# A change to a kernel

A Trainium2 kernel in Tile. Each change is traced through the code before it is run; then its result is given, and at the end why.

## The inputs

From the reference program:

~~~python
kernel_name = 'mk_gnn_ffn_d4_gnn_r8_4c58d2'
~~~

The reference program's inputs, by name, type and shape:

~~~text
x: float32 [6250, 256]
src: int32 [100000]
dst: int32 [100000]
edge_attr_64: float32 [100000, 64]
node_vec1: float32 [6250, 1]
L0_gnn_ln_gamma: float32 [256]
L0_gnn_ln_beta: float32 [256]
L0_gnn_Wq: float32 [256, 256]
L0_gnn_bq: float32 [256]
L0_gnn_Wk: float32 [256, 256]
L0_gnn_bk: float32 [256]
L0_gnn_Wv: float32 [256, 256]
L0_gnn_bv: float32 [256]
L0_gnn_Wskip: float32 [256, 256]
L0_gnn_bskip: float32 [256]
L0_ffn_gamma: float32 [256]
L0_ffn_beta: float32 [256]
L0_ffn_Wr: float32 [256, 8]
L0_ffn_br: float32 [8]
L0_ffn_W1: float32 [8, 256, 512]
L0_ffn_b1: float32 [8, 512]
L0_ffn_W2: float32 [8, 512, 256]
L0_ffn_b2: float32 [8, 256]
L1_gnn_w0: float32 [256, 256]
L1_gnn_w1: float32 [256, 256]
L1_ffn_W_gat: float32 [256, 16]
L1_ffn_att_src: float32 [4, 4]
L1_ffn_att_dst: float32 [4, 4]
L1_ffn_b_gat: float32 [16]
L1_ffn_ln_gamma: float32 [16]
L1_ffn_ln_beta: float32 [16]
L1_ffn_W1: float32 [4, 256, 512]
L1_ffn_b1: float32 [4, 512]
L1_ffn_W2: float32 [4, 512, 256]
L1_ffn_b2: float32 [4, 256]
L1_ffn_edge_index: int32 [2, 131072]
L2_gnn_W_self: float32 [256, 256]
L2_gnn_W_func: float32 [256, 256]
L2_gnn_W_att: float32 [1, 576]
L2_ffn_router_w: float32 [8, 256]
L2_ffn_w1: float32 [8, 256, 256]
L2_ffn_b1: float32 [8, 256]
L2_ffn_w2: float32 [8, 256, 256]
L2_ffn_b2: float32 [8, 256]
L3_gnn_weight: float32 [256, 256]
L3_gnn_attn_l: float32 [4, 64]
L3_gnn_attn_r: float32 [4, 64]
L3_ffn_gate_w: float32 [256, 8]
L3_ffn_gate_b: float32 [8]
L3_ffn_w1: float32 [8, 256, 1024]
L3_ffn_b1: float32 [8, 1024]
L3_ffn_w2: float32 [8, 1024, 256]
L3_ffn_b2: float32 [8, 256]
~~~

## The kernel

This version passes the check below. Parts that the changes do not touch are left out, as marked.

~~~python
import math
from contextlib import ExitStack
import concourse.bass as bass
import concourse.tile as tile
from concourse import mybir
from concourse.bass import ds
# ... lines 7 to 12 stand in the diff
PSUM = bass.MemoryType.PSUM
DRAM = bass.MemoryType.DRAM
N = 6250
D = 256
NT = 49
NP = NT * 128
LAST = N - 128 * (NT - 1)
E0 = 100000
E1 = 131072
CH = 256
# ... lines 23 to 25 left out
FAR = 1 << 20
TOKG = [(g * 4, min(4, NT - g * 4)) for g in range((NT + 3) // 4)]
# ... lines 28 to 30 left out
    return bass.AP(tensor=a.tensor, offset=a.offset + off, ap=[[0, 128], [1, n]])
class Kern:
    def __init__(self, tc, ctx, A, out):
        self.tc, self.nc, self.ctx, self.A, self.out = tc, tc.nc, ctx, A, out
        self.keep = ctx.enter_context(tc.tile_pool(name="keep", bufs=1))
        self.dram = ctx.enter_context(tc.tile_pool(name="dram", bufs=1, space=DRAM))
        self.constants()
    def constants(self):
        nc, keep = self.nc, self.keep
        jp = keep.tile([128, 128], I, name="jp")
        nc.gpsimd.iota(jp, pattern=[[1, 128]], base=0, channel_multiplier=-1)
        self.ident = keep.tile([128, 128], F, name="ident")
        nc.vector.tensor_scalar(self.ident, jp, 0.0, None, op0=ALU.is_equal)
        self.identb = keep.tile([128, 128], BF, name="identb")
        nc.vector.tensor_scalar(self.identb, jp, 0.0, None, op0=ALU.is_equal)
        self.before = keep.tile([128, 128], F, name="before")
        nc.vector.tensor_scalar(self.before, jp, 0.0, None, op0=ALU.is_gt)
        self.ones = keep.tile([128, 128], F, name="ones")
        nc.vector.memset(self.ones, 1.0)
        self.iota = keep.tile([128, 128], F, name="iota")
        nc.gpsimd.iota(self.iota, pattern=[[1, 128]], base=0, channel_multiplier=0,
                       allow_small_or_imprecise_dtypes=True)
        self.iotab = keep.tile([128, 128], BF, name="iotab")
# ... lines 54 to 56 left out
    def load_x(self, pool):
        nc, x = self.nc, self.A["x"]
        X = self.X = pool.tile([128, NT, D], F, name="X")
# ... lines 60 to 65 left out
    def rstd(self, pool, mv, name, n=NT):
# ... lines 67 to 77 left out
        mv = pool.tile([128, NT, 2], F, name=name + "mv")
# ... lines 79 to 81 left out
    def norm_stats2(self, pool, work, name):
        mv, rs = self.norm_stats(pool, work, name)
        mv2 = pool.tile([128, NT, 2], F, name=name + "mv2")
        for t in range(NT):
            xn = work.tile([128, D], F, name="xn")
            self.norm(xn, self.X[:, t, :], mv, rs, t)
            self.stats(work, mv2, t, xn)
        return (mv, rs), (mv2, self.rstd(pool, mv2, name + "rs2"))
# ... lines 90 to 92 left out
    def col(self, pool, a, name, n, eng=None):
        t = pool.tile([128, n], F, name=name)
        with self.nc.allow_non_contiguous_dma(reason="a short vector"):
            (eng or self.nc.sync).dma_start(t, a.rearrange("(k p) -> p k", p=128))
        return t
# ... lines 98 to 106 left out
    def bucket_sort(self, ctx, keep, nm, key, oth, E, clamp=None):
        tc, nc = self.tc, self.nc
        parts = 128 if E % 128 == 0 else 125
        C, NCH = E // parts, n_chunks(E)
        NB = NCH * CH // 128
        sl = keep.tile([128, NB, 2], F, name=nm + "sl")
        cb = keep.tile([1, NCH], I, name=nm + "cb")
        used = keep.tile([1, 1], I, name=nm + "us")
        sld = self.dram.tile([128 * NB, 2], F, name=nm + "sld")
        pool = ctx.enter_context(tc.tile_pool(name=nm + "k", bufs=1, side="right"))
        pl = pool.tile([128, C, 2], F, name="pl")
        hi = pool.tile([128, C], F, name="hi")
        base = pool.tile([128, NT], F, name="base")
# ... lines 120 to 126 left out
            ki = wp.tile([128, C], I, name="ki")
            oi = wp.tile([128, C], I, name="oi")
# ... lines 129 to 149 left out
            ni = wp.tile([128, NT], I, name="ni")
            nc.vector.tensor_scalar(ni, pe[:, 64:64 + NT], float(CH - 1), None, op0=ALU.add)
            nc.vector.tensor_scalar(ni, ni, CH.bit_length() - 1, None, op0=ALU.arith_shift_right)
            nf = wp.tile([128, NT], F, name="nf")
# ... lines 154 to 164 left out
            io = wp.tile([NT, NCH], F, name="io")
# ... lines 166 to 176 left out
        return dict(sl=sl, idx=sl.bitcast(I), cb=cb, used=used, NCH=NCH, nm=nm, C=C, pl=pl, hi=hi,
                    base=base, sld=sld)
    def bucket_place(self, ctx, S):
        tc, nc = self.tc, self.nc
        nm, C, pl, hi, base, sl, sld = (S[k] for k in ("nm", "C", "pl", "hi", "base", "sl", "sld"))
        NB = S["NCH"] * CH // 128
        ri = ctx.enter_context(tc.tile_pool(name=nm + "r", bufs=1, side="right")).tile(
            [128, C], I, name="ri")
        with tc.tile_pool(name=nm + "v", bufs=1, side="right") as wp:
            eq = wp.tile([128, C], F, name="eq")
            pos = wp.tile([128, C], F, name="pos")
            cs = wp.tile([128, C], F, name="cs")
            nc.vector.memset(pos, 0.0)
            one = self.ones[:, 0:1].to_broadcast([128, C])
            for b in range(NT):
                nc.vector.tensor_scalar(eq, hi, float(b), None, op0=ALU.is_equal)
                nc.vector.tensor_tensor_scan(cs, one, eq, base[:, b:b + 1],
                                             op0=ALU.mult, op1=ALU.add)
                yield
                nc.vector.tensor_mul(cs, cs, eq)
                nc.vector.tensor_add(pos, pos, cs)
                yield
            nc.vector.tensor_copy(ri, pos)
            nc.vector.tensor_scalar(cs.bitcast(I), ri, 127, None, op0=ALU.bitwise_and)
            nc.vector.tensor_scalar(pos.bitcast(I), ri, 7, None, op0=ALU.arith_shift_right)
            nc.vector.tensor_copy(eq, cs.bitcast(I))
            nc.vector.tensor_copy(cs, pos.bitcast(I))
            nc.vector.scalar_tensor_tensor(eq, eq, float(NB), cs, op0=ALU.mult, op1=ALU.add)
            nc.vector.tensor_scalar(hi, hi, float(NT), float(FAR), op0=ALU.is_ge, op1=ALU.mult)
            nc.vector.tensor_add(ri, eq, hi)
        for c in range(C):
            s = nc.gpsimd.indirect_dma_start(
                out=sld, out_offset=bass.IndirectOffsetOnAxis(ap=ri[:, c:c + 1], axis=0),
                in_=pl[:, c, :], in_offset=None, bounds_check=128 * NB - 1, oob_is_err=False)
            tc.declare_no_dep(s.ins, group=nm + "sc", reason="each edge has a row of its own")
            tc.add_to_no_dep_group(nm + "sc", s.ins)
            if c % 5 in (1, 4):
# ... lines 214 to 219 stand in the diff
        NCH, P = R + NT - 1, 125
        C = E // P
        sl = keep.tile([128, NCH * 2, 3], F, name=nm + "sl")
        cb = keep.tile([1, NCH], I, name=nm + "cb")
        ed = self.dram.tile([R * CH, 3], I, name=nm + "ed")
        with ExitStack() as cx:
            wp = cx.enter_context(tc.tile_pool(name=nm + "w", bufs=1))
            pl = wp.tile([128, C, 3], I, name="pl")
            ki = wp.tile([P, C], I, name="ki")
            oi = wp.tile([P, C], I, name="oi")
            nc.sync.dma_start(ki, key.rearrange("(p c) -> p c", p=P))
            nc.scalar.dma_start(oi, oth.rearrange("(p c) -> p c", p=P))
            nc.vector.tensor_copy(pl[:P, :, 0], oi)
# ... lines 233 to 250 left out
                bp = pp.tile([128, 512], F, name="bp")
# ... lines 252 to 254 left out
        _, v = nc.values_load_multi_w_load_instructions(
            nbad[0:1, 0:1], min_val=0, max_val=E,
            skip_runtime_bounds_check_because="a count of edges")
# ... lines 258 to 263 left out
        with ExitStack() as cx:
            wp = cx.enter_context(tc.tile_pool(name=nm + "x", bufs=1))
            rp = cx.enter_context(tc.tile_pool(name=nm + "y", bufs=2))
# ... lines 267 to 294 left out
                first = rp.tile([128, 1], F, name="first")
# ... lines 296 to 302 left out
                base = rp.tile([128, 1], F, name="base")
# ... lines 304 to 318 left out
        return dict(sl=sl, idx=sl.bitcast(I), cb=cb, NCH=NCH)
    def radix(self, nm, src, dst, E, K, digit):
        tc, nc = self.tc, self.nc
        P = 125
        C = E // P
# ... lines 324 to 363 left out
    def edge_terms(self, out):
        tc, nc, A = self.tc, self.nc, self.A
        C, n = E0 // 125, 50
        ea = A["edge_attr_64"].rearrange("(p c) j -> p c j", p=125)
        with tc.tile_pool(name="ea", bufs=2) as ep:
# ... lines 369 to 376 left out
    def gather(self, out, table, idx):
        return self.nc.gpsimd.indirect_dma_start(
            out=out, out_offset=None, in_=table,
            in_offset=bass.IndirectOffsetOnAxis(ap=idx, axis=0))
    def buckets(self, S, c, group=8):
# ... lines 382 to 387 left out
    def seg_softmax(self, ctx, S, H, VW, width, table, scores, acc, nm, voff=0, beside=()):
        tc, nc = self.tc, self.nc
        gp = ctx.enter_context(tc.tile_pool(name="gat", bufs=4))
        wp = ctx.enter_context(tc.tile_pool(name="att", bufs=2))
        sp = ctx.enter_context(tc.tile_pool(name="atts", bufs=4))
# ... lines 393 to 397 left out
            row = gp.tile([128, 2, width], F, name="row")
# ... lines 399 to 435 left out
        self.nc.vector.tensor_scalar(mb, self.iota, S["sl"][:, 2 * c + k, 1:2], NEG,
                                     op0=ALU.not_equal, op1=ALU.mult)
# ... lines 438 to 444 left out
    def stage1(self, S, other):
        tc, nc, A = self.tc, self.nc, self.A
# ... lines 447 to 449 left out
        with ExitStack() as big:
# ... lines 451 to 468 left out
                    hT = wp.tile([128, 2, 512], F, name="hT")
# ... lines 470 to 479 left out
                        kp = pp.tile([128, 2, 512], F, name="kp")
# ... lines 481 to 496 left out
            bp = big.enter_context(tc.tile_pool(name="s1", bufs=1, side="right"))
            acc = bp.tile([128, NT, 4, 65], F, name="acc")
            nm = bp.tile([128, NT, 4], F, name="nm")
            nc.gpsimd.memset(acc, 0.0)
            nc.gpsimd.memset(nm, FLOOR)
            with ExitStack() as cx:
# ... lines 503 to 514 left out
                    P = ps.tile([128, 2, 2, 2, 128], F, name="P")
# ... lines 516 to 531 left out
                steps = self.bucket_place(cx, other)
# ... lines 533 to 537 left out
            X = self.load_x(self.ctx.enter_context(tc.tile_pool(name="x", bufs=1)))
            with ExitStack() as cx:
                mp = cx.enter_context(tc.tile_pool(name="s1e", bufs=1))
                wp = cx.enter_context(tc.tile_pool(name="s1ew", bufs=3))
                rl = self.divisor(mp, acc[:, :, :, 64], "rl")
                mv, rs = self.norm_stats(mp, wp, "s1b")
                for t in range(NT):
# ... lines 545 to 547 left out
                    nc.vector.tensor_mul(u, acc[:, t, :, :64],
                                         rl[:, t, :].unsqueeze(2).to_broadcast([128, 4, 64]))
                    uf = u.rearrange("p h c -> p (h c)")
                    nc.vector.tensor_add(uf, uf, sk)
                    xn = wp.tile([128, D], F, name="xn")
# ... lines 553 to 561 stand in the diff
            with ExitStack() as cx:
                mp = cx.enter_context(tc.tile_pool(name="s3st", bufs=1))
                wp = cx.enter_context(tc.tile_pool(name="s3w", bufs=3))
                pp = cx.enter_context(tc.tile_pool(name="s3p", bufs=2, space=PSUM))
                W = self.kxm(mp, "W01", [A["L1_gnn_w0"], A["L1_gnn_w1"]])
                mv, rs = self.norm_stats(mp, wp, "s3")
                for t in range(NT):
                    hT = self.norm_T(wp, pp, mv, rs, t)
# ... lines 570 to 595 stand in the diff
    def norm_T(self, wp, pp, mv, rs, t, xn=None):
        nc = self.nc
        if xn is None:
            xn = wp.tile([128, D], F, name="xn")
        self.norm(xn, self.X[:, t, :], mv, rs, t)
        tps = pp.tile([128, 2, 128], F, name="tps")
        for k in range(2):
            nc.tensor.transpose(tps[:, k, :], xn[:, k * 128:(k + 1) * 128], self.ident)
        hT = wp.tile([128, 2, 128], F, name="hT")
        nc.scalar.activation(hT, tps, AF.Copy)
        return hT
    def norm_cols(self, wp, pp, out, t0, n, norms, affine=None, residual=False,
                  store=None):
        nc, X = self.nc, self.X
        tps = pp.tile([128, 2, 512], F, name="tps4", bufs=1)
        for i in range(n):
            t = t0 + i
            xn = wp.tile([128, D], F, name="xn")
            self.norm(xn, X[:, t, :], *norms[0], t)
            for mr in norms[1:]:
                self.norm(xn, xn, *mr, t)
            for k in range(2):
                nc.tensor.transpose(tps[:, k, i * 128:(i + 1) * 128],
                                    xn[:, k * 128:(k + 1) * 128], self.ident)
            if residual:
                nc.vector.tensor_add(X[:, t, :], X[:, t, :], xn)
            if store is not None:
                nc.sync.dma_start(store[t * 128:(t + 1) * 128, :], xn)
        for k in range(2):
            if affine is None:
                nc.scalar.activation(out[:, k], tps[:, k, :n * 128], AF.Copy)
            else:
                nc.scalar.activation(out[:, k], tps[:, k, :n * 128], AF.Identity,
                                     scale=affine[0][:, k:k + 1], bias=affine[1][:, k:k + 1])
    def logits(self, mp, pp, xT, w, E, bias=None):
        nc = self.nc
        wt = self.kxm(mp, "wg", [w])
        L = mp.tile([128, NT, E], F, name="L")
        lp = pp.tile([128, 512], F, name="lp", bufs=1)
        lv = lp[:, :NT * E].rearrange("p (t e) -> p t e", e=E)
        for t in range(NT):
            for k in range(2):
                nc.tensor.matmul(lv[:, t, :], xT[:, k, t * 128:(t + 1) * 128], wt[:, k, :],
                                 start=(k == 0), stop=(k == 1))
        if bias is None:
            nc.vector.tensor_copy(L, lv)
        else:
            bt = mp.tile([128, E], F, name="bg")
            nc.scalar.dma_start(bt, row_bc(bias, E))
            nc.vector.tensor_add(L, lv, bt.unsqueeze(1).to_broadcast([128, NT, E]))
        return L
# ... lines 647 to 669 left out
    def gates(self, mp, L, E, soft):
        nc = self.nc
        m1, o1 = self.top(mp, L, E, "t1")
        nc.vector.scalar_tensor_tensor(L, o1, NEG, L, op0=ALU.mult, op1=ALU.add)
        m2, o2 = self.top(mp, L, E, "t2")
        s = mp.tile([128, NT], F, name="gsum")
        if soft:
            nc.vector.tensor_sub(m2, m2, m1)
            nc.scalar.activation(m2, m2, AF.Exp)
            nc.vector.memset(m1, 1.0)
        nc.vector.tensor_add(s, m1, m2)
        if not soft:
            nc.vector.tensor_scalar(s, s, 1e-12, None, op0=ALU.max)
        nc.vector.reciprocal(s, s)
# ... lines 684 to 695 stand in the diff
        r = mp.tile([n, 128], F, name="b1r")
        nc.scalar.dma_start(r, b.rearrange("e (k p) -> (e k) p", p=128))
        bp = pp.tile([128, 512], F, name="lp", bufs=1)
        nc.tensor.transpose(bp[:, :n], r, self.ident[:n, :n])
# ... lines 700 to 757 stand in the diff
        at = [bp.tile([128, NT], I, name="at%d" % j) for j in range(2)]
        tok = bp.tile([128, R], I, name="tok")
        eb = bp.tile([1, NS], I, name="eb")
        with ExitStack() as cx:
            mp = cx.enter_context(tc.tile_pool(name="slm", bufs=1))
            wp = cx.enter_context(tc.tile_pool(name="slw", bufs=2))
            pp = cx.enter_context(tc.tile_pool(name="slp", bufs=1, space=PSUM))
            wide = [128, NT, E]
            oh = mp.tile(wide, F, name="ohs")
            nc.vector.tensor_add(oh, ones[0], ones[1])
            ohf = oh.rearrange("p t e -> p (t e)")
            inn = pp.tile([128, 512], F, name="inn")
            nc.tensor.matmul(inn[:, :NT * E], self.before, ohf, start=True, stop=True)
            tot = pp.tile([128, 512], F, name="tots")
            nc.tensor.matmul(tot[:, :NT * E], self.ones, ohf, start=True, stop=True)
            cnt = mp.tile([128, E, NT], F, name="cnts")
# ... lines 774 to 776 left out
            ni = mp.tile([128, E], I, name="nis")
# ... lines 778 to 822 left out
                ol = wp.tile([128, 128, G], BF, name="ol")
                nc.vector.tensor_tensor(ol, io, spread(lane, 128), ALU.is_equal)
                orr = wp.tile([128, 2, R, G], BF, name="orr")
# ... lines 826 to 835 left out
    def routed(self, xd, ones, shares, E, H, W, b2, affine=None):
        tc, nc, X = self.tc, self.nc, self.X
        KH = H // 128
        NS = (2 * NP + E * (CH - 1)) // CH
        O2, O3 = 2 * H, 2 * H + KH * D
        yd = self.dram.tile([NS * CH, D], F, name="yd%d_%d" % (E, H))
        with ExitStack() as big:
            bp = big.enter_context(tc.tile_pool(name="rt", bufs=1))
            at, tok, eb = self.slots2(bp, ones, E, NS)
            with ExitStack() as cx:
# ... lines 846 to 849 left out
                def second(c, hT, w, bb):
                    y = wp.tile([128, 2, D], F, name="yr")
                    for i in range(2):
                        yp = pp.tile([128, D], F, name="yp")
                        for k in range(KH):
                            nc.tensor.matmul(yp, hT[:, k, i * 128:(i + 1) * 128],
                                             w[:, O2 + k * D:O2 + (k + 1) * D],
                                             start=(k == 0), stop=(k == KH - 1))
                        nc.vector.tensor_add(y[:, i], yp, bb)
                    nc.sync.dma_start(yd[c * CH:(c + 1) * CH, :].rearrange("(i p) d -> p i d", p=128), y)
                held = None
                for c in range(NS):
# ... lines 862 to 869 left out
                    bb = ww.tile([128, D], F, name="br")
# ... lines 871 to 881 left out
                    else:
                        for k in range(2):
                            nc.scalar.activation(xe[:, k], tps[:, k], AF.Identity,
                                                 scale=affine[0][:, k:k + 1],
                                                 bias=affine[1][:, k:k + 1])
                    hT = wp.tile([128, KH, CH], F, name="hr")
                    for m in range(KH):
                        hp = pp.tile([128, CH], F, name="hp")
                        for k in range(2):
                            nc.tensor.matmul(hp, w[:, k * H + m * 128:k * H + (m + 1) * 128],
                                             xe[:, k], start=(k == 0), stop=(k == 1))
                        nc.scalar.activation(hT[:, m], hp, AF.Gelu, bias=w[:, O3 + m:O3 + m + 1])
                    if held is not None:
                        second(*held)
                    held = (c, hT, w, bb)
                second(*held)
            with ExitStack() as cx:
                wp = cx.enter_context(tc.tile_pool(name="rtc", bufs=6))
                for t in range(NT):
                    for j in range(2):
                        y = wp.tile([128, D], F, name="yc%d" % j)
# ... lines 903 to 928 stand in the diff
        def scores(c, row, b, wp, sp):
            dd = sp.tile([128, 2 * H], F, name="dd")
            nc.vector.tensor_copy(dd, DD[:, ds(b, 1), :].rearrange("p o h -> p (o h)"))
            s = source(c, row, sp)
            P = ps.tile([128, H, 2, 128], F, name="P")
            mb = [self.mask(sp, S, c, k) for k in range(2)]
            for h0 in range(0, H, nh):
                for k in range(2):
                    nc.tensor.matmul(P[:, h0:h0 + nh, k, :], mb[k],
                                     self.identb.unsqueeze(1).to_broadcast([128, nh, 128]),
# ... lines 939 to 954 left out
    def parts(self, out, r, x):
        nc = self.nc
        nc.scalar.activation(out[0], x, AF.Copy)
        nc.vector.tensor_sub(r, x, out[0])
        nc.scalar.activation(out[1], r, AF.Copy)
        nc.vector.tensor_sub(out[2], r, out[1])
    def edges4(self, cx, S, td, DD, acc, M, EC=48, G=4):
        tc, nc = self.tc, self.nc
        NCH, B = S["NCH"], 2 * G
        kp = cx.enter_context(tc.tile_pool(name="e4k", bufs=1))
        gp = cx.enter_context(tc.tile_pool(name="e4g", bufs=6))
        wp = cx.enter_context(tc.tile_pool(name="e4w", bufs=3))
        sp = cx.enter_context(tc.tile_pool(name="e4s", bufs=4))
        ep_ = cx.enter_context(tc.tile_pool(name="e4e", bufs=2))
        ps = cx.enter_context(tc.tile_pool(name="e4p", bufs=2, space=PSUM))
        pt = cx.enter_context(tc.tile_pool(name="e4t", bufs=1, space=PSUM))
        locb = kp.tile([128, S["NCH"] * 2], BF, name="locb4")
        nc.vector.tensor_copy(locb, S["sl"][:, :, 1])
# ... lines 973 to 975 left out
        nc.gpsimd.iota(kb, pattern=[[0, 1]], base=0, channel_multiplier=1)
# ... lines 977 to 984 left out
        sel = kp.tile([96, B, 128], BF, name="sel4")
# ... lines 986 to 1147 left out
        tc, nc, A = self.tc, self.nc, self.A
# ... lines 1149 to 1168 left out
                    xT = m1.tile([128, 2, NP], F, name="xT")
# ... lines 1170 to 1219 left out
        tc, nc, A, X = self.tc, self.nc, self.A, self.X
# ... lines 1221 to 1258 left out
                    nc.vector.tensor_add(s, row[:, :, D + 1:D + 2], S["sl"][:, 2 * c:2 * c + 2, 2:3])
# ... lines 1260 to 1267 left out
                none = mp.tile([128, NT], F, name="none")
# ... lines 1269 to 1286 left out
        tc, nc, A = self.tc, self.nc, self.A
# ... lines 1288 to 1304 left out
        tc, nc, A, X = self.tc, self.nc, self.A, self.X
# ... lines 1306 to 1325 left out
                xp = pp.tile([128, D], F, name="xp")
# ... lines 1327 to 1352 left out
    def stage8(self):
        tc, nc, A, X = self.tc, self.nc, self.A, self.X
        g = lambda n: A["L3_ffn_" + n]
        E, H = 8, 1024
# ... lines 1357 to 1362 left out
        with ExitStack() as big:
            bp = big.enter_context(tc.tile_pool(name="s8", bufs=1))
# ... lines 1365 to 1434 left out
                def second(e, s0, w, hT, w2, b2):
                    for i in range((w + 127) // 128):
                        n = min(128, w - i * 128)
                        yp = pp.tile([128, D], F, name="yp")
                        for k in range(KH):
                            nc.tensor.matmul(yp[:n], hT[:, k, i * 128:i * 128 + n], w2[:, k, :],
                                             start=(k == 0), stop=(k == KH - 1))
                        y = wp.tile([128, D], F, name="y8", bufs=4)
                        nc.vector.tensor_add(y[:n], yp[:n], b2[:n])
                        r = e * CAP + s0 + i * 128
                        nc.sync.dma_start(yd[r:r + n, :], y[:n])
# ... lines 1446 to 1477 left out
            with ExitStack() as cx:
                mp = cx.enter_context(tc.tile_pool(name="s8e", bufs=1))
                wp = cx.enter_context(tc.tile_pool(name="s8f", bufs=4))
                to = []
# ... lines 1482 to 1485 left out
                for t in range(NT):
# ... lines 1487 to 1489 left out
                    for i in range(3):
# ... lines 1491 to 1496 left out
                        nc.vector.copy_predicated(y, bad, to[i])
                    nc.vector.tensor_add(X[:, t, :], X[:, t, :], y)
    def store_x(self):
# ... lines 1500 to 1502 left out
                              X[:, t:t + 8, :])
        nc.sync.dma_start(self.out[(NT - 1) * 128:N, :], X[:LAST, NT - 1, :])
# ... lines 1505 to 1526 stand in the diff
    import concourse.bacc as bacc
    from concourse.bass_utils import run_bass_kernel_spmd
    nc = bacc.Bacc("TRN2", target_bir_lowering=False, num_devices=1)
    arrays, A = {}, {}
    for name, a in inputs.items():
        if name in UNUSED:
            continue
        a = np.asarray(a)
        if name in TRANSPOSED:
            name, a = name + "_T", a.T
        a = np.ascontiguousarray(a)
# ... lines 1538 to 1544 stand in the diff
        a = np.ascontiguousarray(np.concatenate(
            [cut(w1), cut(w2), b1.reshape(E, H // 128, 128).transpose(0, 2, 1)], axis=2))
        arrays[f"in_{name}_dram"] = a
        A[name] = nc.dram_tensor(f"in_{name}_dram", a.shape, F, kind="ExternalInput").ap()
    out = nc.dram_tensor("out_0_dram", (N, D), F, kind="ExternalOutput").ap()
    with tile.TileContext(nc) as tc, ExitStack() as ctx:
        build(tc, ctx, A, out)
    r = run_bass_kernel_spmd(nc, [arrays], core_ids=[0])
    return r.results[0]["out_0_dram"]
~~~

## The check

Each version is built for the chip and then run in the instruction-level simulator with its race detector on. The run must end, and the outputs must be finite and agree with the reference within bounds. A version can fail by a data race, a semaphore race, a deadlock, NaN or inf, wrong values, a read of memory that it has not written, or a refusal by the build. The simulator fills memory that was never written with NaN and refuses most reads of bytes that still belong to an earlier tile. Tile gives a tile its slot at its first write; tiles of one tag take their slots in the order in which the code first writes them, while other ready work may be reordered; a deadlock over slots is found when the kernel is built. The race detector takes semaphore waits and drains, with what follows from them, as order. Queue order serves between TensorE's matmuls and transposes, except in the row-tile case below; on another engine it does not order a compute instruction's write after an earlier compute instruction's read, whatever the distance. It also counts as data races, when nothing orders them, two engines on one PSUM bank and 32-partition quadrant, reads included; two matmuls from different row tiles of one tiling mode into one bank and quadrant; and two Pool instructions in which different Q7 cores both read or both write the same 16 partitions, the cores being counted from each operand's start partition. A wait on an engine's compute instruction covers its earlier compute instructions. Most reads of SBUF or PSUM bytes last written under another tensor's name are refused, padding included.

## Change 1, to the kernel above

~~~diff
--- before.py
+++ after.py
@@ -7,6 +7,8 @@
 F = mybir.dt.float32
 I = mybir.dt.int32
 BF = mybir.dt.bfloat16
+H16 = mybir.dt.float16
+I16 = mybir.dt.int16
 AF = mybir.ActivationFunctionType
 ALU = mybir.AluOpType
 AX = mybir.AxisListType
@@ -214,6 +216,236 @@
                 yield
         nc.gpsimd.dma_start(sl.rearrange("p b w -> p (b w)"),
                             sld.rearrange("(p b) w -> p (b w)", p=128))
+    def bucket_move(self, cx, keep, nm, key, oth, E, clamp=None, BT=6):
+        tc, nc = self.tc, self.nc
+        P = 128 if E % 128 == 0 else 125
+        C = E // P
+        NG = -(-C // ((128 * 128 - 7 * NT) // P))
+        GC = -(-C // NG)
+        W = (P * GC + 7 * NT + 127) // 128
+        NCH = (E + 7 * NT * NG + NT * (CH - 1)) // CH
+        NB = 2 * NCH
+        groups = [(g, g * GC, min(GC, C - g * GC)) for g in range(NG)]
+        sl = keep.tile([128, NB, 2], F, name=nm + "sl")
+        cb = keep.tile([1, NCH], I, name=nm + "cb")
+        used = keep.tile([1, 1], I, name=nm + "us")
+        sld = self.dram.tile([NB * 16, 8], I, name=nm + "sld")
+        self.made[nm] = dict(sl=sl, idx=sl.bitcast(I), cb=cb, used=used, NCH=NCH)
+        kp = cx.enter_context(tc.tile_pool(name=nm + "k", bufs=1))
+        wp = cx.enter_context(tc.tile_pool(name=nm + "w", bufs=2))
+        pp = cx.enter_context(tc.tile_pool(name=nm + "p", bufs=1, space=PSUM))
+        one = kp.tile([128, 128], H16, name="one16")
+        bef = kp.tile([128, 128], H16, name="bef16")
+        idt = kp.tile([128, 2, 128], H16, name="idt16")
+        nc.vector.memset(one, 1.0)
+        nc.vector.tensor_copy(bef, self.before)
+        nc.vector.tensor_copy(idt[:, 0], self.ident)
+        nc.vector.tensor_scalar(idt[:, 1], self.ident, 128.0, None, op0=ALU.mult)
+        ko = kp.tile([128, 2 * NT - 1], H16, name="ko16")
+        nc.vector.memset(ko, 0.0)
+        nc.vector.memset(ko[:, NT - 1:NT], 1.0)
+        iot = kp.tile([128, 128, BT], H16, name="iot16")
+        nc.vector.tensor_copy(iot, self.iota.unsqueeze(2).to_broadcast([128, 128, BT]))
+        ki = kp.tile([128, C], I, name="ki")
+        oi = kp.tile([128, C], I, name="oi")
+        if P < 128:
+            nc.vector.memset(ki[96:128], NP)
+            nc.vector.memset(oi[96:128], 0)
+        nc.sync.dma_start(ki[:P], key.rearrange("(p c) -> p c", p=P))
+        nc.scalar.dma_start(oi[:P], oth.rearrange("(p c) -> p c", p=P))
+        hi = kp.tile([128, C], H16, name="hi16")
+        v2 = kp.tile([128, 2, C], H16, name="v16")
+        pos = kp.tile([128, C], F, name="pos")
+        posi = pos.bitcast(I)
+        nc.vector.memset(posi, 0)
+        for h in range(0, NB, C):
+            n = min(C, NB - h)
+            nc.sync.dma_start(sld.rearrange("(p b) w -> p (b w)", p=128)[:, h:h + n], posi[:, :n])
+        nc.vector.tensor_scalar(posi, ki, 7, None, op0=ALU.arith_shift_right)
+        nc.vector.tensor_copy(hi, posi)
+        nc.vector.tensor_scalar(ki, ki, 127, None, op0=ALU.bitwise_and)
+        if clamp is None:
+            nc.vector.tensor_scalar(pos, oi, 128.0, 1.0, op0=ALU.mult, op1=ALU.add)
+        else:
+            nc.vector.tensor_scalar(pos, oi, float(clamp), 128.0, op0=ALU.min, op1=ALU.mult)
+            nc.vector.tensor_scalar(pos, pos, 1.0, None, op0=ALU.add)
+        nc.vector.tensor_add(oi, pos, ki)
+        nc.vector.tensor_scalar(ki, oi, 10, None, op0=ALU.arith_shift_right)
+        nc.vector.tensor_copy(v2[:, 0], ki)
+        nc.vector.tensor_scalar(ki, oi, 1023, None, op0=ALU.bitwise_and)
+        nc.vector.tensor_copy(v2[:, 1], ki)
+        yield
+        halves = [(h, min(512, C - h)) for h in range(0, C, 512)]
+        big = pp.tile([128, 2, 512], F, name="big")
+        small = lambda: pp.tile([128, 512], F, name="small")
+        def isb(b):
+            q = wp.tile([128, C], H16, name="isb")
+            nc.vector.tensor_scalar(q, hi, float(b), None, op0=ALU.is_equal)
+            return q
+        for b in range(NT):
+            q = isb(b)
+            for i, (h, n) in enumerate(halves):
+                nc.tensor.matmul(big[:NT, i, :n], ko[:, NT - 1 - b:2 * NT - 1 - b], q[:, h:h + n],
+                                 start=(b == 0), stop=(b == NT - 1))
+            yield
+        cnt = kp.tile([NT, C], F, name="cnt")
+        for i, (h, n) in enumerate(halves):
+            nc.scalar.activation(cnt[:, h:h + n], big[:NT, i, :n], AF.Copy)
+        keepon = oi.bitcast(F)[:NT]
+        nc.vector.memset(keepon, 1.0)
+        for g, c0, n in groups:
+            nc.vector.memset(keepon[:, c0:c0 + 1], 0.0)
+        inc = ki.bitcast(F)[:NT]
+        nc.vector.tensor_tensor_scan(inc, keepon, cnt, 0.0, op0=ALU.mult, op1=ALU.add)
+        n8i = kp.tile([NT, NG], I, name="n8i")
+        for g, c0, n in groups:
+            nc.vector.tensor_scalar(n8i[:, g:g + 1], inc[:, c0 + n - 1:c0 + n], 7.0, None, op0=ALU.add)
+        nc.vector.tensor_scalar(n8i, n8i, 3, None, op0=ALU.arith_shift_right)
+        n8 = kp.tile([NT, NG], F, name="n8")
+        nc.vector.tensor_copy(n8, n8i)
+        yield
+        t = small()
+        nc.tensor.matmul(t[:NT, :NG], self.before[:NT, :NT], n8, start=True, stop=True)
+        l8 = kp.tile([NT, NG], F, name="l8")
+        nc.vector.tensor_copy(l8, t[:NT, :NG])
+        run = kp.tile([NT, NG], F, name="run8")
+        nc.vector.tensor_tensor_scan(run, self.ones[:NT, :NG], n8, 0.0, op0=ALU.mult, op1=ALU.add)
+        ni = kp.tile([NT, 1], I, name="ni")
+        nc.vector.tensor_scalar(ni, run[:, NG - 1:NG], float(CH // 8 - 1), None, op0=ALU.add)
+        nc.vector.tensor_scalar(ni, ni, (CH // 8).bit_length() - 1, None, op0=ALU.arith_shift_right)
+        nf = kp.tile([NT, 1], F, name="nf")
+        nc.vector.tensor_copy(nf, ni)
+        t = small()
+        nc.tensor.matmul(t[:NT, 0:1], self.before[:NT, :NT], nf, start=True, stop=True)
+        nc.tensor.matmul(t[:1, 4:5], nf, self.ones[:NT, 0:1], start=True, stop=True)
+        cbeg = kp.tile([NT, 1], F, name="cbeg")
+        nc.vector.tensor_copy(cbeg, t[:NT, 0:1])
+        nc.vector.tensor_copy(used, t[:1, 4:5])
+        far = kp.tile([NT, NG], F, name="far8")
+        nc.vector.tensor_sub(far, run, n8)
+        nc.vector.tensor_sub(far, far, l8)
+        nc.vector.scalar_tensor_tensor(far, cbeg.to_broadcast([NT, NG]), float(CH // 8), far,
+                                       op0=ALU.mult, op1=ALU.add)
+        yield
+        cend = kp.tile([NT, 1], F, name="cend")
+        nc.vector.tensor_add(cend, cbeg, nf)
+        io = oi.bitcast(F)[:NT, :NCH]
+        nc.gpsimd.iota(io, pattern=[[1, NCH]], base=0, channel_multiplier=0,
+                       allow_small_or_imprecise_dtypes=True)
+        nc.vector.tensor_scalar(io, io, cend, None, op0=ALU.is_ge)
+        for h in range(0, NCH, 512):
+            n = min(512, NCH - h)
+            t = small()
+            nc.tensor.matmul(t[:1, :n], self.ones[:NT, 0:1], io[:, h:h + n], start=True, stop=True)
+            nc.vector.tensor_scalar(cb[:, h:h + n], t[:1, :n], float(NT - 1), None, op0=ALU.min)
+        yield
+        nc.vector.tensor_sub(inc, inc, cnt)
+        for g, c0, n in groups:
+            nc.vector.scalar_tensor_tensor(inc[:, c0:c0 + n], l8[:, g:g + 1].to_broadcast([NT, n]), 8.0,
+                                           inc[:, c0:c0 + n], op0=ALU.mult, op1=ALU.add)
+        ci = cnt.bitcast(I)
+        rl = kp.tile([128, 2, C], H16, name="rl16")
+        first = rl[:NT]
+        nc.vector.tensor_copy(ci, inc)
+        nc.vector.tensor_scalar(oi[:NT], ci, 7, None, op0=ALU.arith_shift_right)
+        nc.vector.tensor_copy(first[:, 1], oi[:NT])
+        nc.vector.tensor_scalar(oi[:NT], ci, 127, None, op0=ALU.bitwise_and)
+        nc.vector.tensor_copy(first[:, 0], oi[:NT])
+        nc.vector.memset(pos, float(1 << 15))
+        yield
+        for b in range(NT):
+            q = isb(b)
+            for i, (h, n) in enumerate(halves):
+                nc.tensor.matmul(big[:, i, :n], bef, q[:, h:h + n], start=True, stop=False)
+                for j in range(2):
+                    nc.tensor.matmul(big[:, i, :n], idt[:NT, j, b:b + 1].to_broadcast([NT, 128]),
+                                     first[:, j, h:h + n], start=False, stop=(j == 1))
+                nc.vector.copy_predicated(pos[:, h:h + n], q.bitcast(I16)[:, h:h + n], big[:, i, :n])
+            yield
+        nc.vector.tensor_copy(ki, pos)
+        nc.vector.tensor_scalar(oi, ki, 7, None, op0=ALU.arith_shift_right)
+        nc.vector.tensor_copy(rl[:, 1], oi)
+        nc.vector.tensor_scalar(oi, ki, 127, None, op0=ALU.bitwise_and)
+        nc.vector.tensor_copy(rl[:, 0], oi)
+        q8 = kp.tile([128, 16], F, name="q8")
+        nc.gpsimd.iota(q8, pattern=[[1, 16]], base=0, channel_multiplier=16,
+                       allow_small_or_imprecise_dtypes=True)
+        yield
+        for g, c0, n in groups:
+            mv = pp.tile([128, 2, W], F, name="mv")
+            for c in range(c0, c0 + n, BT):
+                k = min(BT, c0 + n - c)
+                spread = lambda v, m: v[:, c:c + k].unsqueeze(1).to_broadcast([128, m, k])
+                ol = wp.tile([128, 128, BT], H16, name="ol")
+                nc.vector.tensor_tensor(ol[:, :, :k], iot[:, :, :k], spread(rl[:, 0], 128), ALU.is_equal)
+                orr = wp.tile([128, 3, W, BT], H16, name="orr")
+                nc.vector.tensor_tensor(orr[:, 2, :, :k], iot[:, :W, :k], spread(rl[:, 1], W),
+                                        ALU.is_equal)
+                for j in range(2):
+                    nc.vector.tensor_tensor(orr[:, j, :, :k], orr[:, 2, :, :k], spread(v2[:, j], W),
+                                            ALU.mult)
+                for i in range(k):
+                    nc.tensor.matmul(mv, ol[:, :, i], orr[:, 0:2, :, i], start=(c + i == c0),
+                                     stop=(c + i == c0 + n - 1))
+                yield
+            lo = wp.tile([128, W], F, name="mlo")
+            nc.scalar.activation(lo, mv[:, 1], AF.Copy)
+            nc.vector.scalar_tensor_tensor(lo, mv[:, 0], 1024.0, lo, op0=ALU.mult, op1=ALU.add)
+            t = small()
+            nc.tensor.transpose(t[:W, :128], lo, self.ident)
+            vt = wp.tile([128, 128], I, name="vt")
+            nc.vector.tensor_copy(vt[:W], t[:W, :128])
+            t = small()
+            nc.tensor.matmul(t[:, 0:NT], l8[:, g:g + 1].to_broadcast([NT, 128]), self.ident[:NT, :NT],
+                             start=True, stop=True)
+            nc.tensor.matmul(t[:, 64:64 + NT], far[:, g:g + 1].to_broadcast([NT, 128]),
+                             self.ident[:NT, :NT], start=True, stop=True)
+            nc.tensor.matmul(t[:, 128:129], n8[:, g:g + 1].to_broadcast([NT, 128]),
+                             self.ones[:NT, 0:1], start=True, stop=True)
+            tr = wp.tile([128, 129], F, name="tr")
+            nc.scalar.activation(tr, t[:, 0:129], AF.Copy)
+            df = wp.tile([128, NT], F, name="df")
+            nc.vector.tensor_copy(df[:, 0:1], tr[:, 64:65])
+            nc.vector.tensor_sub(df[:, 1:NT], tr[:, 65:64 + NT], tr[:, 64:63 + NT])
+            ge = wp.tile([128, 16, NT], F, name="ge", bufs=1)
+            wide = [128, 16, NT]
+            nc.vector.tensor_tensor(ge, q8.unsqueeze(2).to_broadcast(wide),
+                                    tr[:, 0:NT].unsqueeze(1).to_broadcast(wide), ALU.is_ge)
+            nc.vector.tensor_mul(ge, ge, df.unsqueeze(1).to_broadcast(wide))
+            to = wp.tile([128, 16], F, name="to")
+            nc.vector.tensor_reduce(to, ge, AX.X, ALU.add)
+            nc.vector.tensor_add(to, to, q8)
+            out = wp.tile([128, 16], F, name="outp")
+            nc.vector.tensor_scalar(out, q8, tr[:, 128:129], float(FAR), op0=ALU.is_ge, op1=ALU.mult)
+            ti = wp.tile([128, 16], I, name="ti")
+            nc.vector.tensor_add(ti, to, out)
+            for j in range(16):
+                s = nc.gpsimd.indirect_dma_start(
+                    out=sld, out_offset=bass.IndirectOffsetOnAxis(ap=ti[:W, j:j + 1], axis=0),
+                    in_=vt[:W, 8 * j:8 * j + 8], in_offset=None, bounds_check=NB * 16 - 1,
+                    oob_is_err=False)
+                tc.declare_no_dep(s.ins, group=nm + "sc", reason="each piece has slots of its own")
+                tc.add_to_no_dep_group(nm + "sc", s.ins)
+                if j % 4 == 3:
+                    yield
+        for r0 in range(0, NB, 128):
+            n = min(128, NB - r0)
+            x = wp.tile([128, 128], I, name="xs")
+            nc.sync.dma_start(x[:n], sld[r0 * 16:(r0 + n) * 16, :].rearrange("(r k) w -> r (k w)", k=16))
+            xf = wp.tile([128, 128], F, name="xf")
+            nc.vector.tensor_copy(xf[:n], x[:n])
+            t = small()
+            nc.tensor.transpose(t[:, :n], xf[:n], self.ident[:n, :n])
+            none = wp.tile([128, 128], F, name="none")
+            nc.vector.tensor_scalar(none[:, :n], t[:, :n], 0.0, -256.0, op0=ALU.is_equal, op1=ALU.mult)
+            z = wp.tile([128, 128], I, name="zs")
+            nc.vector.tensor_scalar(z[:, :n], t[:, :n], 1.0, 0.0, op0=ALU.subtract, op1=ALU.max)
+            zz = wp.tile([128, 128], I, name="zz")
+            nc.vector.tensor_scalar(zz[:, :n], z[:, :n], 127, None, op0=ALU.bitwise_and)
+            nc.vector.tensor_add(sl[:, r0:r0 + n, 1], zz[:, :n], none[:, :n])
+            nc.vector.tensor_scalar(sl.bitcast(I)[:, r0:r0 + n, 0], z[:, :n], 7, None,
+                                    op0=ALU.arith_shift_right)
+            yield
     def in_order(self, keep, nm, key, oth, E, extra):
         tc, nc = self.tc, self.nc
         R = (E + CH - 1) // CH
@@ -553,9 +785,9 @@
                     self.norm(xn, X[:, t, :], mv, rs, t)
                     nc.vector.scalar_tensor_tensor(xn, uf, 0.0, xn, op0=ALU.max, op1=ALU.add)
                     nc.vector.tensor_add(X[:, t, :], X[:, t, :], xn)
-    def stage3(self, S):
+    def stage3(self, S, routes):
         tc, nc, A, X = self.tc, self.nc, self.A, self.X
-        wd = self.dram.tile([NP, D], F, name="w1d")
+        wd = self.dram.tile([NP, 3, D], BF, name="w1d")
         with ExitStack() as big:
             bp = big.enter_context(tc.tile_pool(name="s3", bufs=1))
             acc = bp.tile([128, NT, D], F, name="acc3")
@@ -570,26 +802,44 @@
                     wps = pp.tile([128, 512], F, name="wps")
                     for k in range(2):
                         nc.tensor.matmul(wps, hT[:, k, :], W[:, k, :], start=(k == 0), stop=(k == 1))
-                    nc.vector.tensor_copy(acc[:, t, :], wps[:, :D])
-                    o = wp.tile([128, D], F, name="w1o")
-                    nc.scalar.activation(o, wps[:, D:], AF.Copy)
-                    nc.sync.dma_start(wd[t * 128:(t + 1) * 128, :], o)
+                    nc.scalar.activation(acc[:, t, :], wps[:, :D], AF.Copy)
+                    o = wp.tile([128, 3, D], BF, name="w1o")
+                    r = wp.tile([128, D], F, name="w1r")
+                    self.parts([o[:, j] for j in range(3)], r, wps[:, D:])
+                    nc.sync.dma_start(wd[t * 128:(t + 1) * 128], o)
+            wdf = wd.rearrange("n j d -> n (j d)")
             with ExitStack() as cx:
-                gp = cx.enter_context(tc.tile_pool(name="s3g", bufs=8))
-                sp = cx.enter_context(tc.tile_pool(name="s3s", bufs=4))
-                pp = cx.enter_context(tc.tile_pool(name="s3q", bufs=4, space=PSUM))
-                for c in range(S["NCH"]):
+                kp = cx.enter_context(tc.tile_pool(name="s3k", bufs=1))
+                gp = cx.enter_context(tc.tile_pool(name="s3g", bufs=6))
+                sp = cx.enter_context(tc.tile_pool(name="s3s", bufs=2))
+                pp = cx.enter_context(tc.tile_pool(name="s3q", bufs=2, space=PSUM))
+                NCH, G = S["NCH"], 4
+                iog = kp.tile([128, 128, 2 * G], BF, name="iog")
+                nc.vector.tensor_copy(iog, self.iotab.unsqueeze(2).to_broadcast([128, 128, 2 * G]))
+                locb = kp.tile([128, 2 * NCH], BF, name="locb3")
+                nc.vector.tensor_copy(locb, S["sl"][:, :, 1])
+                steps = routes(cx)
+                for c in range(NCH):
+                    next(steps, None)
                     b = self.buckets(S, c)
+                    if c % G == 0:
+                        n = 2 * min(G, NCH - c)
+                        sel = sp.tile([128, 128, 2 * G], BF, name="sel")
+                        nc.vector.tensor_tensor(
+                            sel[:, :, :n], iog[:, :, :n],
+                            locb[:, 2 * c:2 * c + n].unsqueeze(1).to_broadcast([128, 128, n]),
+                            ALU.is_equal)
                     ps = pp.tile([128, D], F, name="nbp")
                     for k in range(2):
-                        row = gp.tile([128, D], F, name="row3")
-                        self.gather(row, wd, S["idx"][:, 2 * c + k, 0:1])
-                        sel = sp.tile([128, 128], F, name="sel")
-                        nc.vector.tensor_scalar(sel, self.iota, S["sl"][:, 2 * c + k, 1:2], None,
-                                                op0=ALU.is_equal)
-                        nc.tensor.matmul(ps, sel, row, start=(k == 0), stop=(k == 1))
+                        row = gp.tile([128, 3 * D], BF, name="row3")
+                        self.gather(row, wdf, S["idx"][:, 2 * c + k, 0:1])
+                        for j in range(3):
+                            nc.tensor.matmul(ps, sel[:, :, 2 * (c % G) + k], row[:, j * D:(j + 1) * D],
+                                             start=(k + j == 0), stop=(k == 1 and j == 2))
                     ab = acc[:, ds(b, 1), :].rearrange("p o d -> p (o d)")
                     nc.vector.tensor_add(ab, ab, ps)
+                for _ in steps:
+                    pass
             for t in range(NT):
                 nc.vector.scalar_tensor_tensor(X[:, t, :], acc[:, t, :], 0.0, X[:, t, :],
                                                op0=ALU.max, op1=ALU.add)
@@ -684,12 +934,6 @@
         nc.vector.tensor_mul(m1, m1, s)
         nc.vector.tensor_mul(m2, m2, s)
         return (o1, o2), (m1, m2)
-    def dense(self, ones, shares, E):
-        nc = self.nc
-        for o, m in zip(ones, shares):
-            nc.vector.tensor_mul(o, o, m.unsqueeze(2).to_broadcast([128, NT, E]))
-        nc.vector.tensor_add(ones[0], ones[0], ones[1])
-        return ones[0]
     def bias_cols(self, mp, pp, b, E, H):
         nc = self.nc
         n = E * H // 128
@@ -700,58 +944,6 @@
         t = mp.tile([128, n], F, name="b1c")
         nc.vector.tensor_copy(t, bp[:, :n])
         return t
-    def experts(self, xT, G, E, H, W1, b1, W2, b2, beside=()):
-        tc, nc, X = self.tc, self.nc, self.X
-        KH = H // 128
-        with ExitStack() as cx:
-            mp = cx.enter_context(tc.tile_pool(name="xm", bufs=1))
-            wp = cx.enter_context(tc.tile_pool(name="xw", bufs=2))
-            pp = cx.enter_context(tc.tile_pool(name="xp", bufs=3, space=PSUM))
-            bc = self.bias_cols(mp, pp, b1, E, H)
-            b2t = mp.tile([E, D], F, name="b2t")
-            nc.scalar.dma_start(b2t, b2)
-            for t0, n in TOKG:
-                gp = pp.tile([128, 512], F, name="lp", bufs=1)
-                for i in range(n):
-                    nc.tensor.transpose(gp[:E, i * 128:(i + 1) * 128], G[:, t0 + i, :], self.ident)
-                gT = wp.tile([E, 512], F, name="gT")
-                nc.scalar.activation(gT[:, :n * 128], gp[:E, :n * 128], AF.Copy)
-                for i in range(n):
-                    yp = pp.tile([128, D], F, name="yp")
-                    nc.tensor.matmul(yp, gT[:, i * 128:(i + 1) * 128], b2t, start=True, stop=True)
-                    nc.vector.tensor_add(X[:, t0 + i, :], X[:, t0 + i, :], yp)
-            def second(e, t0, n, hT, w2):
-                for i in range(n):
-                    yp = pp.tile([128, D], F, name="yp")
-                    for k in range(KH):
-                        nc.tensor.matmul(yp, hT[:, k, i * 128:(i + 1) * 128], w2[:, k, :],
-                                         start=(k == 0), stop=(k == KH - 1))
-                    t = t0 + i
-                    nc.vector.scalar_tensor_tensor(X[:, t, :], yp, G[:, t, e:e + 1], X[:, t, :],
-                                                   op0=ALU.mult, op1=ALU.add)
-            held = None
-            for e in range(E):
-                w1 = wp.tile([128, 2, H], F, name="w1")
-                nc.sync.dma_start(w1, W1[e].rearrange("(k p) h -> p k h", p=128))
-                w2 = wp.tile([128, KH, D], F, name="w2")
-                nc.scalar.dma_start(w2, W2[e].rearrange("(k p) d -> p k d", p=128))
-                for t0, n in TOKG:
-                    w = n * 128
-                    hT = wp.tile([128, KH, 512], F, name="hidT")
-                    for m in range(KH):
-                        hp = pp.tile([128, 512], F, name="hp")
-                        for k in range(2):
-                            nc.tensor.matmul(hp[:, :w], w1[:, k, m * 128:(m + 1) * 128],
-                                             xT[:, k, t0 * 128:t0 * 128 + w],
-                                             start=(k == 0), stop=(k == 1))
-                        nc.scalar.activation(hT[:, m, :w], hp[:, :w], AF.Gelu,
-                                             bias=bc[:, e * KH + m:e * KH + m + 1])
-                    if held is not None:
-                        second(*held)
-                    held = (e, t0, n, hT, w2)
-                    for _ in range(4):
-                        next(iter(beside), None)
-            second(*held)
     def slots2(self, bp, ones, E, NS):
         tc, nc = self.tc, self.nc
         R, G = 2 * NS, 14
@@ -903,26 +1095,25 @@
                         self.gather(y, yd, at[j][:, t:t + 1])
                         nc.vector.scalar_tensor_tensor(X[:, t, :], y, shares[j][:, t:t + 1],
                                                        X[:, t, :], op0=ALU.mult, op1=ALU.add)
-    def stage2(self, routes):
+    def stage2(self):
         tc, nc, A = self.tc, self.nc, self.A
         g = lambda n: A["L0_ffn_" + n]
+        x2 = self.dram.tile([NP, D], F, name="x2d")
         with ExitStack() as big:
             bp = big.enter_context(tc.tile_pool(name="s2", bufs=1))
-            xT = bp.tile([128, 2, NP], F, name="xT")
+            ga, be = self.col(bp, g("gamma"), "ga", 2), self.col(bp, g("beta"), "be", 2)
             with ExitStack() as cx:
+                mp = cx.enter_context(tc.tile_pool(name="s2x", bufs=1))
                 wp = cx.enter_context(tc.tile_pool(name="s2w", bufs=3))
                 pp = cx.enter_context(tc.tile_pool(name="s2p", bufs=2, space=PSUM))
-                ga, be = self.col(bp, g("gamma"), "ga", 2), self.col(bp, g("beta"), "be", 2)
-                norms = self.norm_stats2(bp, wp, "s2")
+                xT = mp.tile([128, 2, NP], F, name="xT")
+                norms = self.norm_stats2(mp, wp, "s2")
                 for t0, n in TOKG:
-                    self.norm_cols(wp, pp, xT[:, :, t0 * 128:(t0 + n) * 128], t0, n, norms, (ga, be))
-                L = self.logits(bp, pp, xT, g("Wr"), 8, g("br"))
-                G = self.dense(*self.gates(bp, L, 8, soft=True), 8)
-            with ExitStack() as cx:
-                steps = self.bucket_place(cx, routes(cx))
-                self.experts(xT, G, 8, 512, g("W1"), g("b1"), g("W2"), g("b2"), beside=steps)
-                for _ in steps:
-                    pass
+                    self.norm_cols(wp, pp, xT[:, :, t0 * 128:(t0 + n) * 128], t0, n, norms, (ga, be),
+                                   store=x2)
+                L = self.logits(mp, pp, xT, g("Wr"), 8, g("br"))
+                picked = self.gates(bp, L, 8, soft=True)
+            self.routed(x2, *picked, 8, 512, A["moe2"], g("b2"), (ga, be))
     def att_scores(self, ps, S, H, slope, DD, source):
         nc = self.nc
         nh = min(H, 2)
@@ -1505,22 +1696,19 @@
 def build(tc, ctx, A, out):
     K = Kern(tc, ctx, A, out)
     by_dst = K.in_order(K.keep, "sa", A["dst"], A["src"], E0, extra=K.edge_terms)
-    ei, made = A["L1_ffn_edge_index"], {}
-    def routes(cx):
-        made["routes"] = K.bucket_sort(cx, K.keep, "sc", ei[1], ei[0], E1, clamp=N - 1)
-        return made["routes"]
+    ei, K.made = A["L1_ffn_edge_index"], {}
     with ExitStack() as cx:
         by_src = K.bucket_sort(cx, K.keep, "sb", A["src"], A["dst"], E0)
         K.stage1(by_dst, by_src)
-    K.stage2(routes)
-    K.stage3(by_src)
-    K.stage4(made["routes"])
+    K.stage2()
+    K.stage3(by_src, lambda cx: K.bucket_move(cx, K.keep, "sc", ei[1], ei[0], E1, clamp=N - 1))
+    K.stage4(K.made["sc"])
     K.stage5(by_dst)
     K.stage6()
     K.stage7()
     K.stage8()
     K.store_x()
-UNUSED = ("node_vec1", "L1_ffn_W1", "L1_ffn_b1", "L1_ffn_W2", "L2_ffn_w1", "L2_ffn_b1", "L2_ffn_w2")
+UNUSED = ("node_vec1", "L0_ffn_W1", "L0_ffn_b1", "L0_ffn_W2", "L1_ffn_W1", "L1_ffn_b1", "L1_ffn_W2", "L2_ffn_w1", "L2_ffn_b1", "L2_ffn_w2")
 TRANSPOSED = ("L2_gnn_W_self", "L2_gnn_W_func", "L2_ffn_router_w")
 def kernel(**inputs):
     import numpy as np
@@ -1538,7 +1726,9 @@
         arrays[f"in_{name}_dram"] = a
         A[name] = nc.dram_tensor(f"in_{name}_dram", a.shape, mybir.dt.from_np(a.dtype),
                                  kind="ExternalInput").ap()
-    for name, p, w in (("moe4", "L1_ffn_", ("W1", "b1", "W2")), ("moe6", "L2_ffn_", ("w1", "b1", "w2"))):
+    for name, p, w in (("moe2", "L0_ffn_", ("W1", "b1", "W2")),
+                       ("moe4", "L1_ffn_", ("W1", "b1", "W2")),
+                       ("moe6", "L2_ffn_", ("w1", "b1", "w2"))):
         w1, b1, w2 = (np.asarray(inputs[p + i]) for i in w)
         E, H = b1.shape
         cut = lambda a: a.reshape(E, -1, 128, a.shape[-1]).transpose(0, 2, 1, 3).reshape(E, 128, -1)
~~~

### Trace

1. Hunks in order.
- Names `H16`, `I16`.
- New generator `bucket_move`: SBUF pools `sck`, `scw`, PSUM pool `scp` (`big`, `small`, `mv`), DRAM `sld`.
- `stage3`: `wd` becomes three bf16 parts; ScalarE writes `acc`; `parts` reads `wps[:, D:]`.
- Gather loop: grouped bf16 `sel`, six matmuls per `nbp`, `s3q` down to 2 bufs, `next(steps)` per trip.
- `dense` and `experts` removed; Tile derives the waits, so no hand-written one is lost.
- `stage2` stores `x2` and calls `routed` with `moe2`.
- `build`, `UNUSED`, host packing.

2. Sizes for E=131072. P=128, C=1024. (16384-343)//128=125, NG=ceil(1024/125)=9, GC=114, last group c0=912, n=112. W=(14592+343+127)//128=117. NCH=(131072+3087+12495)//256=572, NB=1144. `sld` is [18304, 8], 146432 words, 1144 per partition row.

3. Is `sld` fully zeroed? h=0 copies 1024 columns, h=1024 copies 120, total 1144. `posi` is rewritten afterwards, a write after a DMA read of the same tile, which Tile tracks. The scatters are declared free only within group `scsc`; the readback `x[:n]` is not in it. Closed.

4. PSUM banks in the gather phase: `nbp` 2, `big` [2,512] fp32 2, `small` 1, `mv` 2×117×4=936 bytes, 1. Six of eight; `s3p` is closed by then. In stage 2: `tps4` 2, `lp` 1. In `routed`, `hp` and `yp` do not depend on H.

5. SBUF in the gather phase, per partition. X 50176, `acc3` 50176. `s3k` 2048+2×NCH×2, under 4 KiB; `row3` 6×1536=9216; `sel` 2×2048. `sck`: constants about 2800, `ki`, `oi`, `pos`, `cnt`, `v16`, `rl16` 4096 each, `hi16` 2048, about 29.7 KB. `scw`: `isb` 4096, `ol` 3072, `orr` 2×4212, `ge` 3136, small tiles about 9 KB, about 28 KB. `keep`: new `sl` 9152, `cb` 2288, the two earlier sorts about 20 KB, constants 3 KB. Sum near 210,000 bytes against about 208 KiB = 212,992, which calls for bytes.

6. Step 5 in bytes. X+acc 100352. `s3k`: by_src NCH about (100000+12495)/256=439, `locb` 1760, total 3808. `row3`+`sel` 13312. `sck`: 256+256+512+224+1536=2784; 24576+2048; `q8` 64 and eight small tiles about 400; total 29872. `scw`: 4096+3072+8448+3136=18752; `mlo` 960, `vt` 1024, `tr` 1088, `df` 448, `to`/`outp`/`ti` 384, five readback tiles 5120; total 27776. `keep`: constants 2560+256+256 up to about 3100; `sa` NCH=391+48=439, `sl` 878×12=10536, `cb` 1760; `sb` `sl` 7024, `cb` 1760; `sc` 11472; about 35700. Total about 210,800 bytes, roughly 2 KB under 212,992. Lines 54 to 56 and the exact limit are left out, so this fits narrowly on the printed lines.

7. Counting. `ko` has ones in column 48; the slice `48-b:97-b` puts them at output row b. Halves i=0,1 use separate banks, so each `start=(b == 0)` clears only its own. Counts up to 128 are exact. The scan with `keepon` zero at c0 restarts per group. `n8i` = (n+7)>>3 on whole numbers. `before[k,m]=1` for k<m gives exclusive sums. In the second `small`, the `start=True` write to column 4 clears bits, not data; column 0 is never accumulated on. The `small` bank is read by one engine per tile.

8. Views. `keepon` and `io` are float views of `oi`, `inc` of `ki`; all same tensors, written before reading. NCH=572 ≤ 1024 fits `io`. The Pool `iota` on 49 partitions starts at partition 0, one core per 16 partitions. All two-input vector operands start at partition 0.

9. Positions. `first` = 8·l8 + count in earlier columns, below 14935; the high part ≤116 and low ≤127 are exact in fp16. `idt[:NT,j,b]` broadcast selects row b, weights 1 and 128. Do the K=128 and K=49 matmuls into one bank count as different row tiles? Both start at partition 0 and differ in tiling mode; the two K=49 ones share row tile 0. No conflict under the stated rule. `copy_predicated` takes one PSUM input, and the int16 mask of fp16 1.0 is nonzero. Whether a 2-byte mask with fp32 data is accepted, the Trainium skill does not say. Every edge has one bucket if keys are below 6272. `rl` is overwritten on all 128 partitions after the last matmul reads `first`.

10. Moving values. Packed value oth·128+1+low ≤ 6249·128+128=800000, exact in fp32; high part ≤781, low ≤1023, exact in fp16. Batches: 114/6=19; last group 112=18×6+4, slices `:k`. `mv` output is 234 columns, one group per bank. Position = row·128+lane, so after the transpose `vt[r, lane]` holds it, 0 where empty. ScalarE reads `mv[:,1]`, then VectorE reads `mv[:,0]` in an instruction that also reads `lo`, so it waits on ScalarE.

11. Scatter. Piece id 16r+j matches `q8`. `far` = 32·cbeg + earlier groups' pieces − l8; `ge`×`df` telescopes to `far` of the last bucket with l8 ≤ q, and empty buckets cancel. Pieces past the total get FAR and drop at `bounds_check`. Chunks needed ≤ (134159+49·248)/256=571.5, within 572. Readback: 8×128+120 rows; slot = r·128+k·8+w, transposed to `sl[lane, r]`. Empty slots give index 0 and local −256, matching no `iota` value. Total `yield` count is near 1+49+49+171+36+9+5=320, below 439; the drain covers any rest. `made["sc"]` is set at the first `next`.

12. `stage3`. ScalarE reads `wps[:, :D]` and `wps[:, D:]`, VectorE then reads `wps[:, D:]` together with `out[0]`, which waits on ScalarE's later copy and so covers the earlier. Three bf16 parts carry about 24 bits. `sel` column 2·(c%4)+k; last group c=436 has n=6, columns 0 to 5 read. `next(steps)` comes before the `nbp` group opens, and uses other banks. `sel` with 2 bufs is released every four trips, no cycle.

13. `stage2`. `gates` allocates from `bp` while later pools are open; `L` in `mp` is consumed before closing; the returned tiles come from `bp`. `x2` gets `xn` before the affine, and `routed` applies `affine` after its transpose. All 49 tiles are stored. With E=8, H=512: NT·E=392 ≤512, NS=(12544+2040)//256=56, R=112 ≤128. The weight tile is 2052 floats. The bodies of `slots2` and the weight load are left out.

14. Weighing. No certain fault was found. Open risks, in order met: a build refusal for space (step 6, about 2 KB margin) or for the int16 mask; then unseen limits in `slots2`. The riskiest new access is VectorE reading `mv[:, 0]` in the bank ScalarE reads, closed by `lo` being an input of `nc.vector.scalar_tensor_tensor(lo, mv[:, 0], 1024.0, lo, ...)`. The forecast is a pass, with a build refusal as the main alternative.

Verdict before the run: it passes the check (chance of passing: 62 in 100).

### Result

The version read memory that it had not written, or went out of bounds.

~~~text
RuntimeError: Attempt to read data for psum tensor small_51142 (id: 2504) accessed memory that's potentially conflicting with
  - yp_46208 (line 1045, 
~~~

## Trying a fix

The message: a read of PSUM tensor `small_51142` touches bytes last written as `yp_46208`, made at line 1045, which counts to `yp` in `routed`, run earlier by `stage2`. In `bucket_move`, three matmuls fill one `small` tile per group: columns 0 to 48, 64 to 112 and 128. `nc.scalar.activation(tr, t[:, 0:129], AF.Copy)` then reads all 129 columns, so columns 49 to 63 and 113 to 127, 30 in all, are read without having been written in this tile. That copy is the change's own. The other reads of `small`, `big` and `mv` cover only written columns. A repair can read just the three written ranges. Later lines use only those of `tr`, so three copies at the same offsets suffice and leave its readers alone.

~~~diff
--- before.py
+++ after.py
@@ -404,5 +404,7 @@
                              self.ones[:NT, 0:1], start=True, stop=True)
             tr = wp.tile([128, 129], F, name="tr")
-            nc.scalar.activation(tr, t[:, 0:129], AF.Copy)
+            nc.scalar.activation(tr[:, 0:NT], t[:, 0:NT], AF.Copy)
+            nc.scalar.activation(tr[:, 64:64 + NT], t[:, 64:64 + NT], AF.Copy)
+            nc.scalar.activation(tr[:, 128:129], t[:, 128:129], AF.Copy)
             df = wp.tile([128, NT], F, name="df")
             nc.vector.tensor_copy(df[:, 0:1], tr[:, 64:65])
~~~

Each copy reads exactly what one matmul wrote, and the 30 gap columns of `tr` are never read: its uses are 0 to 48, 64 to 112 and 128. All three copies run on ScalarE, so no second engine enters the bank, and no space is added. The remaining risk is a fault hidden behind this one, in the piece scatter, the readback of `sld` or the values in stage 4. Steps 10 and 11 hold on recount, so a pass is likely. Chance of passing: 85 in 100.

The patched version passed the check.

The run confirms that three copies of the written ranges satisfy the check, and that no second fault was hidden behind the read; the patched version was not run on a chip. The patch removes exactly the refused read: the 30 unwritten columns are no longer read. Every column of `tr` that a later line uses holds the same value as before, so the patch meets the rule of the check and changes no result. It gives up no part of the change, adding two short ScalarE copies per group. No other printed place needs mending.

## Why change 1 failed

The deciding rule is the check's: most reads of SBUF or PSUM bytes last written under another tensor's name are refused, and this copy's is one of them. These lines came with the change, so nothing protected them before. Later lines never use the gap columns of `tr`, so only the checker objects: the Trainium skill's page "PSUM — Partial Sum Buffer" states that bytes a matmul leaves unwritten keep their old data and stay readable. On a chip. This was not run.

The trace in hindsight. No step visited `nc.scalar.activation(tr, t[:, 0:129], AF.Copy)`. Step 11 checked only the arithmetic built on `tr`: "`ge`×`df` telescopes to `far` of the last bucket with l8 ≤ q". It assumed that the evacuation read only what the matmuls wrote. Step 7 closed this tag with "The `small` bank is read by one engine per tile", which answers bank conflicts, not coverage. Setting the three written ranges, 49+49+1=99 columns, against the 129 read shows the gap from printed lines alone.

Step 14's "No certain fault was found" therefore rested on a read that was not checked, and its riskiest access was the wrong one. The sizes of step 2, the space sum of about 210,800 bytes and the 320 yields recount correctly. Step 6's "eight small tiles" in `sck` are nine on the printed lines, which moves the sum by less than 100 bytes. The risks it ranked first, space and the int16 mask, were not faults: the build accepted both, and the patched version keeps them.

To carry over. Where several matmuls pack results at spaced offsets into one fresh PSUM tile and a single copy evacuates the whole span, list the written columns and partitions with real numbers and compare them with the range read; the check refuses a gap whose bytes were last written under another tensor's name, even when no later line uses it. The same comparison serves for any read of a tile that is only partly written.
